# A change to a kernel

A Trainium2 kernel in raw Bass. Each change is traced through the code before it is run; then its result is given, and at the end why.

## The inputs

From the reference program:

~~~python
kernel_name = 'mk_conv_seq_d2_conv_nchw256_d025b5'
~~~

The reference program's inputs, by name, type and shape:

~~~text
x: float32 [2, 256, 64, 64]
L0_conv_mask: float32 [2, 1, 32, 32]
L0_conv_Wq: float32 [256, 256]
L0_conv_bq: float32 [256]
L0_conv_Wk: float32 [256, 256]
L0_conv_bk: float32 [256]
L0_conv_Wv: float32 [256, 256]
L0_conv_bv: float32 [256]
L0_conv_Wf: float32 [256, 512]
L0_conv_bf: float32 [256]
L1_conv_edge_w: float32 [256, 1, 3, 3]
L1_conv_edge_gamma: float32 [256]
L1_conv_edge_beta: float32 [256]
L1_conv_edge_mean: float32 [256]
L1_conv_edge_var: float32 [256]
L1_conv_fc1_w: float32 [16, 256]
L1_conv_fc2_w: float32 [256, 16]
L1_conv_fusion_w: float32 [256, 512]
L1_conv_fusion_b: float32 [256]
L1_conv_bn1_gamma: float32 [256]
L1_conv_bn1_beta: float32 [256]
L1_conv_bn1_mean: float32 [256]
L1_conv_bn1_var: float32 [256]
L1_conv_deform_w: float32 [256, 1, 3, 3]
L1_conv_balance_w: float32 [256, 256]
L1_conv_balance_b: float32 [256]
L1_conv_bn2_gamma: float32 [256]
L1_conv_bn2_beta: float32 [256]
L1_conv_bn2_mean: float32 [256]
L1_conv_bn2_var: float32 [256]
~~~

## The kernel

This version passes the check below. Parts that the changes do not touch are left out, as marked.

~~~python
from contextlib import ExitStack
import concourse.bass as bass
from concourse import mybir
F32 = mybir.dt.float32
F32R = mybir.dt.float32r
ALU = mybir.AluOpType
ACT = mybir.ActivationFunctionType
AX = mybir.AxisListType
P = 128
B, C, HH, WW = 2, 256, 64, 64
N = HH * WW
CT = C // P
HEADS = 8
HD = C // HEADS
QS = float(HD) ** -0.5
CH = 512
NCH = N // CH
MT = N // P
PAIRS = B * HEADS // 2
UNITS = PAIRS * NCH
ROWS = CH // WW
PW = WW + 2
PR = HH + 2
SPLIT = 3 * HD
NSUB = CH // P
MB = N // CH
MAXMM = 2 * NSUB * MB
EPS = 1e-5
HID = C // 16
TAPS = 9
VEC = ["bq", "bk", "bf", "edge_gamma", "edge_beta", "edge_mean", "edge_var", "fusion_b",
       "bn1_gamma", "bn1_beta", "bn1_mean", "bn1_var", "balance_b",
       "bn2_gamma", "bn2_beta", "bn2_mean", "bn2_var"]
NVEC = len(VEC)
NORMS = [("edge", None), ("bn1", "fusion_b"), ("bn2", "balance_b")]
WEIGHTS = [("wq", CT, CT), ("wk", CT, CT), ("wv", CT, CT), ("wf", CT, 2 * CT), ("fu", CT, 2 * CT), ("ba", CT, CT)]
def setup_phase(nc, dram, keep):
    blocks = [(w, ot, kt) for w, ots, kts in WEIGHTS for ot in range(ots) for kt in range(kts)]
    with ExitStack() as ctx:
        sb = lambda name, shape, dt=F32: ctx.enter_context(nc.sbuf_tensor(name, shape, dt))
        sem = lambda name: ctx.enter_context(nc.semaphore(name))
# ... lines 42 to 52 left out
        ps = [ctx.enter_context(nc.psum_tensor(f"ps{i}", [P, CH], F32)) for i in range(4)]
# ... lines 54 to 65 left out
        def _(sp):
            for w, ots, kts in WEIGHTS:
                sp.dma_start(raw[w][:, :, :], dram[w].rearrange("(t p) k -> p t k", p=P)).then_inc(loaded, 16)
            sp.dma_start(raw_fc1[:, :], dram["fc1"]).then_inc(loaded, 16)
            sp.dma_start(raw_fc2[:, :, :], dram["fc2"].rearrange("(t p) k -> p t k", p=P)).then_inc(loaded, 16)
            for i, v in enumerate(VEC):
                sp.dma_start(raw_vec[CT * i:CT * i + CT, :], dram[v].rearrange("(t p) -> t p", p=P)).then_inc(loaded, 16)
            sp.dma_start(taps[:, :, :], dram["edge_w"].rearrange("(t p) a h w -> p t (a h w)", p=P)).then_inc(loaded, 16)
            sp.dma_start(keep["dtaps"][:, :, :],
                         dram["deform_w"].rearrange("(t p) a h w -> p t (a h w)", p=P)).then_inc(loaded, 16)
            sp.dma_start(keep["bv"][:, :], dram["bv"].rearrange("(a k) -> a k", a=1).broadcast_to((P, C))).then_inc(loaded, 16)
        @block.gpsimd
        def _(pool):
            ident = keep["ident"]
            nc.gpsimd.memset(ident[:, :], 0.0).then_inc(ident_zero, 1)
            pool.wait_ge(ident_zero, 1)
            nc.gpsimd.affine_select(out=ident[:, :], in_=ident[:, :], compare_op=ALU.not_equal, fill=1.0,
                                    base=0, pattern=[[-1, P]], channel_multiplier=1).then_inc(ident_ready, 1)
        n_turned = 1 + len(blocks) + 2 * CT
        def turned_io(i):
# ... lines 86 to 94 left out
            return raw_fc2[:, t - CT, :], keep["fc2"][:, (t - CT) * P:(t - CT + 1) * P], P, HID
        @block.tensor
        def _(pe):
            pe.wait_ge(ident_ready, 1)
            pe.wait_ge(loaded, 16 * n_loads)
            for i in range(n_turned):
                src, _, rows, cols = turned_io(i)
                if i >= 4:
                    pe.wait_ge(copied, i - 3)
                nc.tensor.transpose(ps[i % 4][0:cols, 0:rows], src, keep["ident"][0:rows, 0:rows]).then_inc(turned, 1)
        @block.scalar
        def _(act):
            act.wait_ge(var_ready, 1)
            nc.scalar.activation(root[:, :], vare[:, :], ACT.Sqrt).then_inc(root_ready, 1)
        @block.vector
        def _(dve):
            n = [0]
            def link(ins):
                n[0] += 1
                ins.then_inc(step, 1)
                dve.wait_ge(step, n[0])
            def take(i):
                _, dst, rows, cols = turned_io(i)
                dve.wait_ge(turned, i + 1)
                nc.vector.tensor_copy(dst, ps[i % 4][0:cols, 0:rows]).then_inc(copied, 1)
            take(0)
            dve.wait_ge(copied, 1)
            col = lambda name: vec[:, VEC.index(name), :]
            link(nc.vector.tensor_scalar(keep["bqs"][:, 0, :], col("bq"), QS, None, ALU.mult))
            link(nc.vector.tensor_copy(keep["bqs"][:, 1, :], col("bk")))
            for j, (norm, _) in enumerate(NORMS):
                link(nc.vector.tensor_scalar(vare[:, CT * j:CT * j + CT], col(f"{norm}_var"), EPS, None, ALU.add))
            nc.vector.memset(t0[:, :], 1.5).then_inc(var_ready, 1)
            dve.wait_ge(root_ready, 1)
            link(nc.vector.reciprocal(inv[:, :], root[:, :]))
            link(nc.vector.tensor_tensor(t0[:, :], inv[:, :], inv[:, :], ALU.mult))
            link(nc.vector.tensor_tensor(t1[:, :], t0[:, :], vare[:, :], ALU.mult))
            link(nc.vector.tensor_scalar(t0[:, :], t1[:, :], -0.5, 1.5, ALU.mult, ALU.add))
            link(nc.vector.tensor_tensor(t1[:, :], t0[:, :], inv[:, :], ALU.mult))
            for j, (norm, bias) in enumerate(NORMS):
                s = keep["nscale"][:, j, :]
                o = keep["nshift"][:, j, :]
                tj = t0[:, CT * j:CT * j + CT]
                link(nc.vector.tensor_tensor(s, t1[:, CT * j:CT * j + CT], col(f"{norm}_gamma"), ALU.mult))
                link(nc.vector.tensor_tensor(tj, s, col(f"{norm}_mean"), ALU.mult))
                link(nc.vector.tensor_tensor(o, col(f"{norm}_beta"), tj, ALU.subtract))
                if bias:
                    link(nc.vector.tensor_tensor(tj, s, col(bias), ALU.mult))
                    link(nc.vector.tensor_tensor(o, o, tj, ALU.add))
            dve.wait_ge(ident_ready, 1)
            dve.wait_ge(loaded, 16 * n_loads)
            for t in range(CT):
                for k in range(TAPS):
                    nc.vector.tensor_scalar(keep["diag"][:, t, k, :], keep["ident"][:, :], taps[:, t, k:k + 1],
                                            None, ALU.mult)
            for i in range(1, n_turned):
                take(i)
def project_phase(nc, dram, keep, scratch):
    with ExitStack() as ctx:
        sb = lambda name, shape, dt=F32: ctx.enter_context(nc.sbuf_tensor(name, shape, dt))
        sem = lambda name: ctx.enter_context(nc.semaphore(name))
# ... lines 156 to 160 left out
        pq = [ctx.enter_context(nc.psum_tensor(f"pq{k}", [P, CH], F32)) for k in range(4)]
        pv = [ctx.enter_context(nc.psum_tensor(f"pvp{k}", [P, 2, C], F32)) for k in range(2)]
# ... lines 163 to 171 left out
        v_stored = sem("v_stored")
        block = ctx.enter_context(nc.Block())
        STEPS = B * NCH
        STORES = 16
        x_rows = dram["x"].rearrange("b (t p) h w -> p (b t) (h w)", p=P)
        @block.sync
        def _(sp):
            sp.sem_inc(qk_stored, 16 * STORES)
            sp.sem_inc(v_stored, 16)
            def load(b, c, p):
                sp.dma_start(x[p][:, :, :], x_rows[:, bass.ds(b * CT, CT), bass.ds(c * CH, CH)]).then_inc(x_loaded[p], 16)
            def store(b, c, n):
                sp.wait_ge(high_ready, 4 * n + 4)
                sp.wait_ge(low_ready, 4 * (n + 1) + 4)
                for part, src in enumerate((high, low)):
                    for t in range(CT):
                        for hpl in range(2):
                            g = b * (HEADS // 2) + t * 2 + hpl
                            sp.dma_start(scratch["q"][bass.ds(g * NCH + c, 1), part, :, :].rearrange("a r n -> (a r) n"),
                                         src[64 * hpl:64 * hpl + 64, t, :].bitcast(F32)).then_inc(qk_stored, 16)
                            sp.dma_start(scratch["k"][bass.ds((g * 2 + part) * 64, 64), bass.ds(c * CH, CH)],
                                         src[64 * hpl:64 * hpl + 64, CT + t, :].bitcast(F32)).then_inc(qk_stored, 16)
                sp.wait_ge(v_copied, 2 * (n + 1) + 2)
                sp.dma_start(scratch["v"][:, bass.ds(b * HEADS, HEADS), bass.ds(c * NSUB * HD, NSUB * HD)],
                             v1[:, :, :, :].rearrange("p h m d -> p h (m d)")).then_inc(v_stored, 16)
            load(0, 0, 0)
            load(0, 1, 1)
            with sp.Fori(0, B) as b:
                with sp.Fori(0, NCH // 2 - 1) as c2:
                    for p in range(2):
                        n = b * NCH + c2 * 2 + p
                        store(b, c2 * 2 + p, n)
                        sp.wait_ge(x_used, n + 1)
                        load(b, c2 * 2 + p + 2, p)
                for p in range(2):
                    c = NCH - 2 + p
                    n = b * NCH + c
                    store(b, c, n)
                    sp.wait_ge(x_used, n + 1)
                    load(B - 1, p, p)
            sp.wait_ge(qk_stored, 16 * STORES * (STEPS + 1))
            sp.wait_ge(v_stored, 16 * (STEPS + 1))
            for p in range(2):
                sp.wait_ge(x_loaded[p], 16 * (STEPS // 2 + 1))
        @block.tensor
        def _(pe):
            with pe.Fori(0, STEPS // 2) as i2:
                for p in range(2):
                    n = i2 * 2 + p
                    pe.wait_ge(x_loaded[p], 16 * i2 + 16)
                    pe.wait_ge(full_ready, 4 * (n + 1))
                    for k in range(4):
                        w = keep["wq" if k < 2 else "wk"]
                        ot = k % 2
                        for kt in range(CT):
                            mm = nc.tensor.matmul(pq[k][:, :], w[:, kt, ot * P:(ot + 1) * P], x[p][:, kt, :],
                                                  start=(kt == 0), stop=(kt == CT - 1))
                        mm.then_inc(qk_ready, 1)
                    pe.wait_ge(v_copied, 2 * (n + 1))
                    for j in range(2):
                        for s in range(2):
                            m = 2 * j + s
                            for kt in range(CT):
                                mm = nc.tensor.matmul(pv[j][:, s, :], x[p][:, kt, m * P:(m + 1) * P],
                                                      keep["wv"][:, kt, :],
                                                      start=(s == 0 and kt == 0), stop=(kt == CT - 1),
                                                      skip_group_check=True)
                        mm.then_inc(v_ready, 1)
                        if j == 1:
                            pe.drain().then_inc(x_used, 1)
        @block.scalar
        def _(act):
            act.sem_inc(full_ready, 4)
            with act.Fori(0, STEPS) as n:
                act.wait_ge(low_ready, 4 * (n + 1))
                for k in range(4):
                    act.wait_ge(qk_ready, 4 * n + k + 1)
                    nc.scalar.activation(full[:, k, :], pq[k][:, :], ACT.Identity, scale=QS if k < 2 else 1.0,
                                         bias=keep["bqs"][:, k // 2, k % 2:k % 2 + 1]).then_inc(full_ready, 1)
        @block.vector
        def _(dve):
            dve.sem_inc(v_copied, 2)
            with dve.Fori(0, STEPS) as n:
                dve.wait_ge(qk_stored, 16 * STORES * (n + 1))
                for k in range(4):
                    dve.wait_ge(full_ready, 4 * (n + 1) + k + 1)
                    nc.vector.tensor_copy(high[:, k, :], full[:, k, :]).then_inc(high_ready, 1)
                dve.wait_ge(v_stored, 16 * (n + 1))
                for j in range(2):
                    dve.wait_ge(v_ready, 2 * n + j + 1)
                    for s in range(2):
                        ins = nc.vector.tensor_tensor(
                            v1[:, :, 2 * j + s, :], pv[j][:, s, :].rearrange("p (h d) -> p h d", h=HEADS),
                            keep["bv"][:, :].rearrange("p (h d) -> p h d", h=HEADS), ALU.add)
                    ins.then_inc(v_copied, 1)
        @block.gpsimd
        def _(pool):
            pool.sem_inc(low_ready, 4)
            with pool.Fori(0, STEPS) as n:
                pool.wait_ge(qk_stored, 16 * STORES * (n + 1))
                for k in range(4):
                    pool.wait_ge(high_ready, 4 * n + k + 1)
                    nc.gpsimd.tensor_tensor(low[:, k, :], full[:, k, :], high[:, k, :].bitcast(F32),
                                            ALU.subtract).then_inc(low_ready, 1)
GROUPS = [3, 3, 2, 3, 3, 3, 3, 2, 3, 3]
GROUP_END = [sum(GROUPS[:k + 1]) for k in range(len(GROUPS))]
PLAIN = MT - sum(GROUPS)
ADDS = sum(GROUPS) - len(GROUPS)
QUADS = MT // 2
SUMS = (len(GROUPS) + PLAIN) // 2
SUM_STEP = [9, 14, 20, 25]
SUM_BUFS = 5
RING = 8
V_LAG = 3
T_ONE, T_QUAD, T_REDUCE, T_HANDOVER = 0.215, 1.0, 0.6, 0.1
TAKE_NUM, TAKE_DEN, INVERT = 2, 6, 24
T_BETWEEN = {TAKE_NUM: 0.65, TAKE_DEN: 0.65, INVERT: 0.15}
def attention_phase(nc, keep, scratch):
    with ExitStack() as ctx:
        sb = lambda name, shape, dt=F32: ctx.enter_context(nc.sbuf_tensor(name, shape, dt))
        sem = lambda name: ctx.enter_context(nc.semaphore(name))
        kk = [sb(f"keys{p}", [SPLIT + 1, 2, N], F32R) for p in range(2)]
        vv = [sb(f"values{p}", [P, 2, MT, HD]) for p in range(2)]
        qq = [sb(f"queries{p}", [SPLIT + 1, 2, CH], F32R) for p in range(2)]
        prob = [sb(f"prob{r}", [P, 2, CH]) for r in range(RING)]
        psum = [sb(f"prob_sum{r}", [P, 2, CH]) for r in range(SUM_BUFS)]
        ones = sb("ones", [P, HD])
        bmax = sb("block_max", [P, 2 * NSUB, MB])
        nmax = sb("negated_max", [P, 2 * NSUB], F32R)
        ident_r = sb("ident_r", [P, P], F32R)
        warm = sb("exp_warm", [P, 1])
        num_even = sb("num_even", [2 * HD, CH])
        den_even = sb("den_even", [2 * HD, CH])
        num = sb("num", [2 * HD, CH])
        den = sb("den", [2 * HD, CH])
        dcol = sb("den_col", [P, 2 * CH // P])
        rcol = sb("rec_col", [P, 2 * CH // P])
        rec = sb("rec", [2 * HD, CH])
        fuse = sb("fuse", [2 * HD, CH])
        st = [ctx.enter_context(nc.psum_tensor(f"st{i}", [P, 2, CH], F32)) for i in range(2)]
        mx = [ctx.enter_context(nc.psum_tensor(f"mx{i}", [P, CH], F32)) for i in range(2)]
        acc = ctx.enter_context(nc.psum_tensor("acc", [P, CH], F32))
        dacc = ctx.enter_context(nc.psum_tensor("dacc", [P, CH], F32))
        kv_loaded = [sem(f"kv_loaded{p}") for p in range(2)]
        q_loaded = [sem(f"q_loaded{p}") for p in range(2)]
        consts = sem("constants_ready")
        scores = sem("scores_ready")
        exp_done = sem("exp_done")
        added = sem("group_added")
        v_done = sem("v_products_done")
        sums_done = sem("sum_products_done")
        mx_ready = sem("max_block_ready")
        mx_taken = sem("max_block_taken")
        nmax_ready = sem("negated_max_ready")
        mrow_ready = sem("max_row_ready")
# ... lines 327 to 337 left out
        fuse_stored = sem("fuse_stored")
        block = ctx.enter_context(nc.Block())
        KV_INC = 16 * 8
        Q_INC = 16 * 6
        @block.sync
        def _(sp):
            sp.sem_inc(den_stored, 16)
            sp.sem_inc(fuse_stored, 16)
            def load_kv(g, p):
                for h in range(2):
                    for r, part in enumerate((0, 1, 0)):
                        row = (g * 2 + part) * 64 + h * HD
                        sp.dma_start(kk[p][r * HD:(r + 1) * HD, h, :].bitcast(F32),
                                     scratch["k"][bass.ds(row, HD), :]).then_inc(kv_loaded[p], 16)
                    sp.dma_start(vv[p][:, h, :, :].rearrange("p m d -> p (m d)"),
                                 scratch["v"][:, bass.ds(g * 2 + h, 1), :].rearrange("p a k -> p (a k)")
                                 ).then_inc(kv_loaded[p], 16)
            def load_q(u, p):
                for h in range(2):
                    for r, part in enumerate((0, 0, 1)):
                        sp.dma_start(qq[p][r * HD:(r + 1) * HD, h, :].bitcast(F32),
                                     scratch["q"][bass.ds(u, 1), part, h * HD:(h + 1) * HD, :].rearrange("a r n -> (a r) n")
                                     ).then_inc(q_loaded[p], 16)
# ... lines 361 to 369 left out
                sp.wait_ge(rcol_stored, 16 * (v + 1))
                sp.wait_ge(fuse_ready, v + 1)
                for h in range(2):
                    sp.dma_start(rec[HD * h:HD * (h + 1), :], row[:, h * CH:(h + 1) * CH].broadcast_to((HD, CH))
                                 ).then_inc(rec_loaded, 16)
                sp.wait_ge(fuse_ready, v + 2)
                sp.dma_start(scratch["fuse"][bass.ds(v, 1), :, :].rearrange("a r n -> (a r) n"), fuse[:, :]
                             ).then_inc(fuse_stored, 16)
            def step(i, p):
                sp.wait_ge(scores, MT * (i + 1))
                load_q(i + 2, p)
                finish(i)
            load_q(0, 0)
            load_kv(0, 0)
            load_q(1, 1)
            load_kv(1, 1)
            def steps(g, upto):
                with sp.Fori(0, upto) as c2:
                    for p in range(2):
                        step(g * NCH + c2 * 2 + p, p)
            steps(0, NCH // 2)
            with sp.Fori(1, PAIRS // 2) as g2:
                for odd in range(2):
                    g = g2 * 2 - 1 + odd
                    sp.wait_ge(v_done, QUADS * (g * NCH + 1))
                    load_kv(g + 1, odd)
                    steps(g, NCH // 2)
            steps(PAIRS - 1, NCH // 2 - 1)
            finish(UNITS - 2)
            finish(UNITS - 1)
            sp.wait_ge(fuse_stored, 16 * (UNITS + 1))
        @block.tensor
        def _(pe):
            pe.sem_inc(v_done, QUADS)
            pe.sem_inc(sums_done, SUMS)
            def score(p, gp, s, h):
                mm = nc.tensor.matmul(st[s % 2][:, h, :], kk[gp][:, h, s * P:(s + 1) * P], qq[p][:, h, :],
                                      start=True, stop=True)
                if h == 1:
                    mm.then_inc(scores, 1)
            def max_block(v, p, gp, j):
                pe.wait_ge(mx_taken, MAXMM * v + j + 1)
                hn, blk = j // MB, j % MB
                h, ns = hn // NSUB, hn % NSUB
                nc.tensor.matmul(mx[j % 2][:, :], qq[p][0:SPLIT, h, ns * P:(ns + 1) * P],
                                 kk[gp][0:SPLIT, h, blk * CH:(blk + 1) * CH],
                                 start=True, stop=True).then_inc(mx_ready, 1)
            def max_rows(v):
                pe.wait_ge(nmax_ready, v + 1)
                for h in range(2):
                    for ns in range(NSUB):
                        i = h * NSUB + ns
                        mm = nc.tensor.matmul(mx[h][:, ns * P:(ns + 1) * P], nmax[:, i:i + 1].broadcast_to((P, P)),
                                              ident_r[:, :], start=(ns == 0), stop=True, skip_group_check=True)
                mm.then_inc(mrow_ready, 1)
            def values(u, gp, q):
                if q == 0:
                    pe.wait_ge(num_ready, u + 1)
                pe.wait_ge(exp_done, MT * u + 2 * q + 2)
                for a in range(2):
                    for h in range(2):
                        i = 2 * a + h
                        mm = nc.tensor.matmul(acc[HD * i:HD * (i + 1), :], vv[gp][:, h, 2 * q + a, :],
                                              prob[(2 * q + a) % RING][:, h, :], start=(q == 0), stop=(q == QUADS - 1))
                mm.then_inc(v_done, 1)
            def sums(u, i):
                if i == 0:
                    pe.wait_ge(den_ready, u + 1)
                k = 2 * i
                if k < len(GROUPS):
                    pe.wait_ge(added, ADDS * (u + 1) + GROUP_END[k + 1] - (k + 2))
                    src = [psum[(k + a) % SUM_BUFS] for a in range(2)]
                else:
                    t = GROUP_END[-1] + k - len(GROUPS)
                    pe.wait_ge(exp_done, MT * u + t + 2)
                    src = [prob[(t + a) % RING] for a in range(2)]
                for a in range(2):
                    for h in range(2):
                        n = 2 * a + h
                        mm = nc.tensor.matmul(dacc[HD * n:HD * (n + 1), :], ones[:, :], src[a][:, h, :],
                                              start=(i == 0), stop=(i == SUMS - 1))
                mm.then_inc(sums_done, 1)
            def unit(u, p, gp, ahead):
                now, reduced, free, block_no = 0.0, 0.0, [0.0, 0.0], 0
                def pace(t, early=0.0):
                    nonlocal now, reduced, block_no
                    now += t
                    while ahead and block_no < MAXMM and free[block_no % 2] <= now + early:
                        max_block(u + 1, 1 - p, ahead[0], block_no)
                        now = max(now, free[block_no % 2]) + T_ONE
                        reduced = max(now, reduced) + T_REDUCE + T_BETWEEN.get(block_no, 0.0)
                        free[block_no % 2] = reduced + T_HANDOVER
                        block_no += 1
                for w, value in (ahead[1] if ahead else ()):
                    pe.wait_ge(w, value)
                for s in range(MT - 2):
                    pe.wait_ge(exp_done, MT * u + s + 1)
                    for h in range(2):
                        score(p, gp, s + 2, h)
                        pace(T_ONE)
                    if s % 2 and s >= V_LAG:
                        pace(0.0, 0.2)
                        values(u, gp, (s - V_LAG) // 2)
                        pace(T_QUAD)
                    if s in SUM_STEP:
                        pace(0.0, 0.2)
                        sums(u, SUM_STEP.index(s))
                        pace(T_QUAD)
                if ahead:
                    for j in range(block_no, MAXMM):
                        max_block(u + 1, 1 - p, ahead[0], j)
                values(u, gp, QUADS - 2)
                sums(u, SUMS - 2)
                if ahead:
                    max_rows(u + 1)
                sums(u, SUMS - 3)
                values(u, gp, QUADS - 1)
                if ahead:
                    pe.wait_ge(mrow_set, 2 * (u + 1) + 2)
                    pe.wait_ge(exp_done, MT * u + MT - 1)
                    for h in range(2):
                        score(1 - p, ahead[0], 0, h)
                sums(u, SUMS - 1)
                if ahead:
                    pe.wait_ge(exp_done, MT * u + MT)
                    for h in range(2):
                        score(1 - p, ahead[0], 1, h)
            def pair(g2, gp, more):
                g = g2 * 2 + gp
                nq = lambda c2: Q_INC * (g * (NCH // 2) + c2 + 1)
                with pe.Fori(0, NCH // 2 - 1) as c2:
                    unit(g * NCH + c2 * 2, 0, gp, (gp, [(q_loaded[1], nq(c2))]))
                    unit(g * NCH + c2 * 2 + 1, 1, gp, (gp, [(q_loaded[0], nq(c2 + 1))]))
                c2 = NCH // 2 - 1
                unit(g * NCH + c2 * 2, 0, gp, (gp, [(q_loaded[1], nq(c2))]))
                nk = KV_INC * (g2 + 1 + gp)
                unit(g * NCH + c2 * 2 + 1, 1, gp,
                     (1 - gp, [(q_loaded[0], nq(c2 + 1)), (kv_loaded[1 - gp], nk)]) if more else None)
            pe.wait_ge(consts, 4)
            pe.wait_ge(q_loaded[0], Q_INC)
            pe.wait_ge(kv_loaded[0], KV_INC)
            for j in range(MAXMM):
                max_block(0, 0, 0, j)
            max_rows(0)
            pe.wait_ge(mrow_set, 2)
            for s in range(2):
                for h in range(2):
                    score(0, 0, s, h)
            with pe.Fori(0, PAIRS // 2 - 1) as g2:
                pair(g2, 0, True)
                pair(g2, 1, True)
            pair(PAIRS // 2 - 1, 0, True)
            pair(PAIRS // 2 - 1, 1, False)
        @block.scalar
        def _(act):
            def rows(v, p):
                act.wait_ge(mrow_ready, v + 1)
                nc.scalar.copy(qq[p][SPLIT:SPLIT + 1, 0, :], mx[0][SPLIT:SPLIT + 1, :]).then_inc(mrow_set, 1)
            def halves(v):
                act.wait_ge(num_ready, v + 1)
                act.wait_ge(v_done, QUADS * (v + 2))
                nc.scalar.copy(num_even[:, :], acc[0:2 * HD, :]).then_inc(num_half, 1)
                act.wait_ge(den_ready, v + 1)
                act.wait_ge(sums_done, SUMS * (v + 2))
                nc.scalar.copy(den_even[:, :], dacc[0:2 * HD, :]).then_inc(den_half, 1)
            def unit(u, p, prev=True, ahead=True):
                for s in range(MT):
                    act.wait_ge(scores, MT * u + s + 1)
                    if s >= RING:
                        act.wait_ge(v_done, QUADS * (u + 1) + (s - RING) // 2 + 1)
                        k = sum(e <= s - RING for e in GROUP_END)
                        act.wait_ge(added, ADDS * (u + 1) + GROUP_END[k] - (k + 1))
                    elif s >= RING - PLAIN:
                        act.wait_ge(v_done, QUADS * (u + 1) - (RING - 2 - s) // 2)
                        act.wait_ge(sums_done, SUMS * (u + 1))
                    else:
                        act.wait_ge(v_done, QUADS * (u + 1) - (RING - 1 - s) // 2)
                        act.wait_ge(added, ADDS * (u + 1))
                    nc.scalar.activation(prob[s % RING][:, :, :], st[s % 2][:, :, :], ACT.Exp).then_inc(exp_done, 1)
                    if s == 1 and prev:
                        halves(u - 1)
                    if s == MT - 3 and ahead:
                        rows(u + 1, 1 - p)
            act.wait_ge(consts, 4)
            nc.scalar.activation(warm[:, :], ones[:, 0:1], ACT.Exp)
            rows(0, 0)
            unit(0, 0, prev=False)
            with act.Fori(0, UNITS // 2 - 1) as u2:
                unit(u2 * 2 + 1, 1)
                unit(u2 * 2 + 2, 0)
            unit(UNITS - 1, 1, ahead=False)
            halves(UNITS - 1)
        @block.vector
        def _(dve):
            dve.sem_inc(mx_taken, 2)
            dve.sem_inc(num_ready, 1)
            dve.sem_inc(den_ready, 1)
            def take_num(v):
                dve.wait_ge(num_half, v + 1)
                dve.wait_ge(fuse_ready, v + 1)
                nc.vector.tensor_tensor(num[:, :], acc[2 * HD:4 * HD, :], num_even[:, :], ALU.add).then_inc(num_ready, 1)
            def take_den(v):
                dve.wait_ge(den_half, v + 1)
                dve.wait_ge(den_stored, 16 * (v + 1))
                nc.vector.tensor_tensor(den[:, :], dacc[2 * HD:4 * HD, :], den_even[:, :], ALU.add).then_inc(den_ready, 1)
            def invert(v):
                dve.wait_ge(dcol_loaded, 16 * (v + 1))
                nc.vector.reciprocal(rcol[:, :], dcol[:, :]).then_inc(rcol_ready, 1)
            def maxima(v, p, prev):
                for j in range(MAXMM):
                    dve.wait_ge(mx_ready, MAXMM * v + j + 1)
                    nc.vector.tensor_reduce(bmax[:, j // MB, j % MB:j % MB + 1], mx[j % 2][:, :], AX.X,
                                            ALU.max).then_inc(mx_taken, 1)
                    if prev is not None:
                        if j == TAKE_NUM:
                            take_num(prev)
                        if j == TAKE_DEN:
                            take_den(prev)
                        if j == INVERT:
                            invert(prev)
                dve.wait_ge(mx_taken, MAXMM * v + MAXMM + 2)
                nc.vector.tensor_reduce(nmax[:, :], bmax[:, :, :], AX.X, ALU.max, negate=True).then_inc(nmax_ready, 1)
                dve.wait_ge(mrow_ready, v + 1)
                nc.vector.tensor_copy(qq[p][SPLIT:SPLIT + 1, 1, :], mx[1][SPLIT:SPLIT + 1, :]).then_inc(mrow_set, 1)
            for p in range(2):
                nc.vector.memset(kk[p][SPLIT:SPLIT + 1, :, :].bitcast(F32), 1.0).then_inc(consts, 1)
            nc.vector.memset(ones[:, :], 1.0).then_inc(consts, 1)
            nc.vector.tensor_copy(ident_r[:, :], keep["ident"][:, :]).then_inc(consts, 1)
            maxima(0, 0, None)
            maxima(1, 1, None)
            with dve.Fori(1, UNITS // 2) as v2:
                maxima(v2 * 2, 0, v2 * 2 - 2)
                maxima(v2 * 2 + 1, 1, v2 * 2 - 1)
            for v in (UNITS - 2, UNITS - 1):
                take_num(v)
                take_den(v)
                invert(v)
        @block.gpsimd
        def _(pool):
            pool.sem_inc(added, ADDS)
            pool.sem_inc(fuse_ready, 1)
            def scale(v):
                pool.wait_ge(num_ready, v + 2)
                pool.wait_ge(rec_loaded, 32 * (v + 1))
                pool.wait_ge(fuse_stored, 16 * (v + 1))
                nc.gpsimd.tensor_tensor(fuse[:, :], num[:, :], rec[:, :], ALU.mult).then_inc(fuse_ready, 1)
            def unit(u, prev=True):
                for k, size in enumerate(GROUPS):
                    first = GROUP_END[k] - size
                    dst = psum[k % SUM_BUFS]
                    if k >= SUM_BUFS:
                        pool.wait_ge(sums_done, SUMS * (u + 1) + (k - SUM_BUFS) // 2 + 1)
                    else:
                        pool.wait_ge(sums_done, SUMS * u + (len(GROUPS) - SUM_BUFS + k) // 2 + 1)
                    for i in range(1, size):
                        n = ADDS * (u + 1) + first - k + i
                        pool.wait_ge(exp_done, MT * u + first + i + 1)
                        if i > 1:
                            pool.wait_ge(added, n - 1)
                        a = prob[first % RING] if i == 1 else dst
                        nc.gpsimd.tensor_tensor(dst[:, :, :], a[:, :, :], prob[(first + i) % RING][:, :, :],
                                                ALU.add).then_inc(added, 1)
                    if k == 5 and prev:
                        scale(u - 1)
            unit(0, prev=False)
            with pool.Fori(1, UNITS) as u:
                unit(u)
            scale(UNITS - 1)
def image_phase(nc, dram, keep, scratch, out):
    with ExitStack() as ctx:
        sb = lambda name, shape, dt=F32: ctx.enter_context(nc.sbuf_tensor(name, shape, dt))
        sem = lambda name: ctx.enter_context(nc.semaphore(name))
# ... lines 642 to 659 left out
        bank = [ctx.enter_context(nc.psum_tensor(f"bank{i}", [P, CH], F32)) for i in range(8)]
# ... lines 661 to 682 left out
        stored = [sem(f"stored{p}") for p in range(2)]
        block = ctx.enter_context(nc.Block())
        XF_INC = 16 * (1 + HEADS // 2)
        x_rows = dram["x"].rearrange("b (t p) h w -> p (b t) (h w)", p=P)
        out_rows = out.rearrange("b (t p) h w -> p (b t) (h w)", p=P)
        def inner(t, ot, c, rows=ROWS, dy=1, dx=1):
            return t[:, ot, bass.ds(c * ROWS + dy, rows), dx:dx + WW]
        as_rows = lambda ap: ap.rearrange("p (r w) -> p r w", w=WW)
        @block.sync
        def _(sp):
            with sp.Fori(0, B) as b:
                sp.wait_ge(y_ready, 2 * NCH * b)
                sp.dma_start(m32[:, :, :].rearrange("p h w -> p (h w)"),
                             dram["mask"].rearrange("b a h w -> (b a) (h w)")[bass.ds(b, 1), :].broadcast_to((P, 1024))
                             ).then_inc(mask_loaded, 16)
                with sp.Fori(0, NCH // 2) as c2:
                    for p in range(2):
                        n = b * (NCH // 2) + c2
                        c = c2 * 2 + p
                        if p == 0:
                            sp.wait_ge(y_ready, 2 * NCH * b + 4 * c2)
                        sp.dma_start(xf[p][:, 0:CT, :], x_rows[:, bass.ds(b * CT, CT), bass.ds(c * CH, CH)]
                                     ).then_inc(xf_loaded[p], 16)
                        for g in range(HEADS // 2):
                            sp.dma_start(xf[p][64 * (g % 2):64 * (g % 2) + 64, CT + g // 2, :],
                                         scratch["fuse"][bass.ds((b * (HEADS // 2) + g) * NCH + c, 1), :, :]
                                         .rearrange("a r n -> (a r) n")).then_inc(xf_loaded[p], 16)
                with sp.Fori(0, NCH // 2) as c2:
                    for p in range(2):
                        c = c2 * 2 + p
                        sp.wait_ge(res_ready, 2 * (b * NCH + c) + 2)
                        sp.dma_start(out_rows[:, bass.ds(b * CT, CT), bass.ds(c * CH, CH)], last[p][:, :, :]
                                     ).then_inc(stored[p], 16)
            for p in range(2):
                sp.wait_ge(stored[p], 16 * B * NCH // 2)
        @block.tensor
        def _(pe):
            pe.wait_ge(borders, 2)
            with pe.Fori(0, B) as b:
                with pe.Fori(0, NCH // 2) as c2:
                    for p in range(2):
# ... lines 724 to 727 left out
                        for ot in range(CT):
                            for kt in range(2 * CT):
                                mm = nc.tensor.matmul(bank[2 * p + ot][:, :], keep["wf"][:, kt, ot * P:(ot + 1) * P],
                                                      xf[p][:, kt, :], start=(kt == 0), stop=(kt == 2 * CT - 1))
                            mm.then_inc(hybrid, 1)
                pe.wait_ge(sum_ready, 2 * b + 2)
                for kt in range(CT):
                    mm = nc.tensor.matmul(bank[4][0:HID, 0:1], keep["fc1"][:, kt, :], ysum[:, kt:kt + 1],
                                          start=(kt == 0), stop=(kt == CT - 1))
                mm.then_inc(hid_mm, 1)
                pe.wait_ge(hid_ready, b + 1)
                for ot in range(CT):
                    mm = nc.tensor.matmul(bank[5][:, ot:ot + 1], keep["fc2"][:, ot * P:(ot + 1) * P], hid[:, :],
                                          start=(ot == 0), stop=True, skip_group_check=True)
                mm.then_inc(z_ready, 1)
                with pe.Fori(0, NCH // 2) as c2:
                    for p in range(2):
# ... lines 745 to 748 left out
                        for ct in range(CT):
                            for k in range(TAPS):
                                mm = nc.tensor.matmul(as_rows(bank[ct][:, :]), keep["diag"][:, ct, k, :],
                                                      inner(y, ct, c, dy=k // 3, dx=k % 3),
                                                      start=(k == 0), stop=(k == TAPS - 1))
                            mm.then_inc(edge_mm, 1)
                        pe.wait_ge(o1_ready, 2 * n)
                        pe.wait_ge(edge_ready, 2 * n + 2)
                        for ot in range(CT):
                            for kt in range(CT):
                                nc.tensor.matmul(as_rows(bank[2 + ot][:, :]), fus[:, kt, ot * P:(ot + 1) * P],
                                                 inner(y, kt, c), start=(kt == 0), stop=False)
                            for kt in range(CT):
                                mm = nc.tensor.matmul(as_rows(bank[2 + ot][:, :]),
                                                      keep["fu"][:, CT + kt, ot * P:(ot + 1) * P],
                                                      as_rows(edge[p][:, kt, :]), start=False, stop=(kt == CT - 1))
                            mm.then_inc(fus_mm, 1)
                with pe.Fori(0, NCH // 2) as c2:
                    for p in range(2):
# ... lines 768 to 772 left out
                        for ot in range(CT):
                            for kt in range(CT):
                                mm = nc.tensor.matmul(bank[4 + 2 * p + ot][:, :], keep["ba"][:, kt, ot * P:(ot + 1) * P],
                                                      dw[:, kt, bass.ds(c * CH, CH)],
                                                      start=(kt == 0), stop=(kt == CT - 1))
                            mm.then_inc(bal_mm, 1)
        @block.scalar
        def _(act):
            with act.Fori(0, B) as b:
                act.wait_ge(hid_mm, b + 1)
                nc.scalar.activation(hid[:, :], bank[4][0:HID, 0:1], ACT.Relu, scale=1.0 / N).then_inc(hid_ready, 1)
                act.wait_ge(z_ready, b + 1)
                nc.scalar.activation(nexp[:, :], bank[5][:, 0:CT], ACT.Exp, scale=-1.0).then_inc(nexp_ready, 1)
                with act.Fori(0, NCH // 2) as c2:
                    for p in range(2):
                        n = b * NCH + c2 * 2 + p
                        c = c2 * 2 + p
                        for ct in range(CT):
                            act.wait_ge(edge_mm, 2 * n + ct + 1)
                            nc.scalar.activation(edge[p][:, ct, :], bank[ct][:, :], ACT.Relu,
                                                 scale=keep["nscale"][:, 0, ct:ct + 1],
                                                 bias=keep["nshift"][:, 0, ct:ct + 1]).then_inc(edge_ready, 1)
                        for ot in range(CT):
                            act.wait_ge(fus_mm, 2 * n + ot + 1)
                            nc.scalar.activation(inner(o1, ot, c), as_rows(bank[2 + ot][:, :]), ACT.Identity,
                                                 scale=keep["nscale"][:, 1, ot:ot + 1],
                                                 bias=keep["nshift"][:, 1, ot:ot + 1]).then_inc(o1_ready, 1)
                with act.Fori(0, NCH // 2) as c2:
                    for p in range(2):
                        n = b * NCH + c2 * 2 + p
                        act.wait_ge(stored[p], 16 * (b * (NCH // 2) + c2))
                        for ot in range(CT):
                            act.wait_ge(bal_mm, 2 * n + ot + 1)
                            nc.scalar.activation(last[p][:, ot, :], bank[4 + 2 * p + ot][:, :], ACT.Identity,
                                                 scale=keep["nscale"][:, 2, ot:ot + 1],
                                                 bias=keep["nshift"][:, 2, ot:ot + 1]).then_inc(last_ready, 1)
        @block.gpsimd
        def _(pool):
            nc.gpsimd.memset(y[:, :, :, :].rearrange("p t r w -> p (t r w)"), 0.0).then_inc(borders, 1)
            nc.gpsimd.memset(o1[:, :, :, :].rearrange("p t r w -> p (t r w)"), 0.0).then_inc(borders, 1)
        @block.vector
        def _(dve):
            NM = 10
            def upsample(b):
                n = [0]
                def link(ins):
                    n[0] += 1
                    ins.then_inc(mstep, 1)
                    if n[0] < NM:
                        dve.wait_ge(mstep, b * NM + n[0])
# ... lines 823 to 839 left out
            with dve.Fori(0, B) as b:
# ... lines 841 to 874 left out
                def deform(c, last_c):
                    n = b * NCH + c
                    dve.wait_ge(o1_ready, 2 * n + (2 if last_c else 4))
                    for k in range(TAPS):
                        for ct in range(CT):
# ... lines 880 to 900 left out
def build(nc, dram, out):
    with ExitStack() as ctx:
        sb = lambda name, shape: ctx.enter_context(nc.sbuf_tensor(name, shape, F32))
# ... lines 904 to 917 left out
        scratch = {
            "q": nc.dram_tensor("q_scratch", [UNITS, 2, 64, CH], F32).ap(),
            "k": nc.dram_tensor("k_scratch", [PAIRS * 2 * 64, N], F32).ap(),
            "v": nc.dram_tensor("v_scratch", [P, B * HEADS, MT * HD], F32).ap(),
            "den": nc.dram_tensor("den_scratch", [UNITS, 2 * CH], F32).ap(),
            "rec": nc.dram_tensor("rec_scratch", [UNITS, 2 * CH], F32).ap(),
            "fuse": nc.dram_tensor("fuse_scratch", [UNITS, 2 * HD, CH], F32).ap(),
# ... lines 925 to 929 left out
_INS = {
# ... lines 931 to 940 left out
def kernel(**inputs):
# ... lines 942 to 947 left out
    for short, name in _INS.items():
        a = _np.ascontiguousarray(inputs[name])
        arrays[f"in_{name}"] = a
        dram[short] = nc.dram_tensor(f"in_{name}", a.shape, _mybir.dt.from_np(a.dtype), kind="ExternalInput").ap()
    out = nc.dram_tensor("out_dram", (B, C, HH, WW), F32, kind="ExternalOutput").ap()
# ... lines 953 to 956 left out
~~~

## The check

Each version is built for the chip and then run in the instruction-level simulator with its race detector on. The run must end, and the outputs must be finite and agree with the reference within bounds. A version can fail by a data race, a semaphore race, a deadlock, NaN or inf, wrong values, a read of memory that it has not written, or a refusal by the build. The simulator fills memory that was never written with NaN and refuses most reads of bytes that still belong to an earlier tile. The race detector takes semaphore waits and drains, with what follows from them, as order. Queue order serves between TensorE's matmuls and transposes, except in the row-tile case below; on another engine it does not order a compute instruction's write after an earlier compute instruction's read, whatever the distance. It also counts as data races, when nothing orders them, two engines on one PSUM bank and 32-partition quadrant, reads included; two matmuls from different row tiles of one tiling mode into one bank and quadrant; and two Pool instructions in which different Q7 cores both read or both write the same 16 partitions, the cores being counted from each operand's start partition. A wait on an engine's compute instruction covers its earlier compute instructions. Most reads of SBUF or PSUM bytes last written under another tensor's name are refused, padding included.

## Change 1, to the kernel above

~~~diff
--- before.py
+++ after.py
@@ -280,10 +280,14 @@
 QUADS = MT // 2
 SUMS = (len(GROUPS) + PLAIN) // 2
 SUM_STEP = [9, 14, 20, 25]
+SUM_ORDER = [0, 1, 2, 3, 5, 4, 6]
+SUM_COUNT = [SUM_ORDER.index(i) + 1 for i in range(SUMS)]
 SUM_BUFS = 5
+BANKS = 3
+TILES = 2 * MT
 RING = 8
 V_LAG = 3
-T_ONE, T_QUAD, T_REDUCE, T_HANDOVER = 0.215, 1.0, 0.6, 0.1
+T_ONE, T_QUAD, T_REDUCE, T_SEEN, T_HANDOVER = 0.215, 1.0, 0.6, 0.2, 0.27
 TAKE_NUM, TAKE_DEN, INVERT = 2, 6, 24
 T_BETWEEN = {TAKE_NUM: 0.65, TAKE_DEN: 0.65, INVERT: 0.15}
 def attention_phase(nc, keep, scratch):
@@ -308,8 +312,8 @@
         rcol = sb("rec_col", [P, 2 * CH // P])
         rec = sb("rec", [2 * HD, CH])
         fuse = sb("fuse", [2 * HD, CH])
-        st = [ctx.enter_context(nc.psum_tensor(f"st{i}", [P, 2, CH], F32)) for i in range(2)]
-        mx = [ctx.enter_context(nc.psum_tensor(f"mx{i}", [P, CH], F32)) for i in range(2)]
+        st = [ctx.enter_context(nc.psum_tensor(f"st{i}", [P, CH], F32)) for i in range(BANKS)]
+        mx = [ctx.enter_context(nc.psum_tensor(f"mx{i}", [P, CH], F32)) for i in range(BANKS)]
         acc = ctx.enter_context(nc.psum_tensor("acc", [P, CH], F32))
         dacc = ctx.enter_context(nc.psum_tensor("dacc", [P, CH], F32))
         kv_loaded = [sem(f"kv_loaded{p}") for p in range(2)]
@@ -376,7 +380,7 @@
                 sp.dma_start(scratch["fuse"][bass.ds(v, 1), :, :].rearrange("a r n -> (a r) n"), fuse[:, :]
                              ).then_inc(fuse_stored, 16)
             def step(i, p):
-                sp.wait_ge(scores, MT * (i + 1))
+                sp.wait_ge(scores, TILES * (i + 1))
                 load_q(i + 2, p)
                 finish(i)
             load_q(0, 0)
@@ -402,16 +406,16 @@
         def _(pe):
             pe.sem_inc(v_done, QUADS)
             pe.sem_inc(sums_done, SUMS)
-            def score(p, gp, s, h):
-                mm = nc.tensor.matmul(st[s % 2][:, h, :], kk[gp][:, h, s * P:(s + 1) * P], qq[p][:, h, :],
-                                      start=True, stop=True)
-                if h == 1:
-                    mm.then_inc(scores, 1)
+            def score(u, p, gp, i):
+                pe.wait_ge(exp_done, TILES * (u + 1) + max(i - BANKS + 1, 0))
+                s, h = i // 2, i % 2
+                nc.tensor.matmul(st[i % BANKS][:, :], kk[gp][:, h, s * P:(s + 1) * P], qq[p][:, h, :],
+                                 start=True, stop=True).then_inc(scores, 1)
             def max_block(v, p, gp, j):
                 pe.wait_ge(mx_taken, MAXMM * v + j + 1)
                 hn, blk = j // MB, j % MB
                 h, ns = hn // NSUB, hn % NSUB
-                nc.tensor.matmul(mx[j % 2][:, :], qq[p][0:SPLIT, h, ns * P:(ns + 1) * P],
+                nc.tensor.matmul(mx[j % BANKS][:, :], qq[p][0:SPLIT, h, ns * P:(ns + 1) * P],
                                  kk[gp][0:SPLIT, h, blk * CH:(blk + 1) * CH],
                                  start=True, stop=True).then_inc(mx_ready, 1)
             def max_rows(v):
@@ -425,7 +429,7 @@
             def values(u, gp, q):
                 if q == 0:
                     pe.wait_ge(num_ready, u + 1)
-                pe.wait_ge(exp_done, MT * u + 2 * q + 2)
+                pe.wait_ge(exp_done, TILES * (u + 1) + 4 * q + 4)
                 for a in range(2):
                     for h in range(2):
                         i = 2 * a + h
@@ -441,7 +445,7 @@
                     src = [psum[(k + a) % SUM_BUFS] for a in range(2)]
                 else:
                     t = GROUP_END[-1] + k - len(GROUPS)
-                    pe.wait_ge(exp_done, MT * u + t + 2)
+                    pe.wait_ge(exp_done, TILES * (u + 1) + 2 * t + 4)
                     src = [prob[(t + a) % RING] for a in range(2)]
                 for a in range(2):
                     for h in range(2):
@@ -450,50 +454,42 @@
                                               start=(i == 0), stop=(i == SUMS - 1))
                 mm.then_inc(sums_done, 1)
             def unit(u, p, gp, ahead):
-                now, reduced, free, block_no = 0.0, 0.0, [0.0, 0.0], 0
+                now, reduced, free, block_no = 0.0, 0.0, [0.0] * BANKS, 0
                 def pace(t, early=0.0):
                     nonlocal now, reduced, block_no
                     now += t
-                    while ahead and block_no < MAXMM and free[block_no % 2] <= now + early:
+                    while ahead and block_no < MAXMM and free[block_no % BANKS] <= now + early:
                         max_block(u + 1, 1 - p, ahead[0], block_no)
-                        now = max(now, free[block_no % 2]) + T_ONE
-                        reduced = max(now, reduced) + T_REDUCE + T_BETWEEN.get(block_no, 0.0)
-                        free[block_no % 2] = reduced + T_HANDOVER
+                        now = max(now, free[block_no % BANKS]) + T_ONE
+                        reduced = max(now + T_SEEN, reduced) + T_REDUCE + T_BETWEEN.get(block_no, 0.0)
+                        free[block_no % BANKS] = reduced + T_HANDOVER
                         block_no += 1
                 for w, value in (ahead[1] if ahead else ()):
                     pe.wait_ge(w, value)
-                for s in range(MT - 2):
-                    pe.wait_ge(exp_done, MT * u + s + 1)
-                    for h in range(2):
-                        score(p, gp, s + 2, h)
+                for s in range(MT - 1):
+                    for i in range(2 * s + BANKS, min(2 * s + BANKS + 2, TILES)):
+                        score(u, p, gp, i)
                         pace(T_ONE)
                     if s % 2 and s >= V_LAG:
-                        pace(0.0, 0.2)
                         values(u, gp, (s - V_LAG) // 2)
                         pace(T_QUAD)
                     if s in SUM_STEP:
-                        pace(0.0, 0.2)
                         sums(u, SUM_STEP.index(s))
                         pace(T_QUAD)
                 if ahead:
                     for j in range(block_no, MAXMM):
                         max_block(u + 1, 1 - p, ahead[0], j)
                 values(u, gp, QUADS - 2)
-                sums(u, SUMS - 2)
+                sums(u, SUM_ORDER[-3])
                 if ahead:
                     max_rows(u + 1)
-                sums(u, SUMS - 3)
+                sums(u, SUM_ORDER[-2])
                 values(u, gp, QUADS - 1)
                 if ahead:
                     pe.wait_ge(mrow_set, 2 * (u + 1) + 2)
-                    pe.wait_ge(exp_done, MT * u + MT - 1)
-                    for h in range(2):
-                        score(1 - p, ahead[0], 0, h)
-                sums(u, SUMS - 1)
-                if ahead:
-                    pe.wait_ge(exp_done, MT * u + MT)
-                    for h in range(2):
-                        score(1 - p, ahead[0], 1, h)
+                    for i in range(BANKS):
+                        score(u + 1, 1 - p, ahead[0], i)
+                sums(u, SUM_ORDER[-1])
             def pair(g2, gp, more):
                 g = g2 * 2 + gp
                 nq = lambda c2: Q_INC * (g * (NCH // 2) + c2 + 1)
@@ -512,9 +508,8 @@
                 max_block(0, 0, 0, j)
             max_rows(0)
             pe.wait_ge(mrow_set, 2)
-            for s in range(2):
-                for h in range(2):
-                    score(0, 0, s, h)
+            for i in range(BANKS):
+                score(0, 0, 0, i)
             with pe.Fori(0, PAIRS // 2 - 1) as g2:
                 pair(g2, 0, True)
                 pair(g2, 1, True)
@@ -533,23 +528,26 @@
                 act.wait_ge(sums_done, SUMS * (v + 2))
                 nc.scalar.copy(den_even[:, :], dacc[0:2 * HD, :]).then_inc(den_half, 1)
             def unit(u, p, prev=True, ahead=True):
-                for s in range(MT):
-                    act.wait_ge(scores, MT * u + s + 1)
-                    if s >= RING:
-                        act.wait_ge(v_done, QUADS * (u + 1) + (s - RING) // 2 + 1)
-                        k = sum(e <= s - RING for e in GROUP_END)
-                        act.wait_ge(added, ADDS * (u + 1) + GROUP_END[k] - (k + 1))
-                    elif s >= RING - PLAIN:
-                        act.wait_ge(v_done, QUADS * (u + 1) - (RING - 2 - s) // 2)
-                        act.wait_ge(sums_done, SUMS * (u + 1))
-                    else:
-                        act.wait_ge(v_done, QUADS * (u + 1) - (RING - 1 - s) // 2)
-                        act.wait_ge(added, ADDS * (u + 1))
-                    nc.scalar.activation(prob[s % RING][:, :, :], st[s % 2][:, :, :], ACT.Exp).then_inc(exp_done, 1)
-                    if s == 1 and prev:
+                for i in range(TILES):
+                    s, h = i // 2, i % 2
+                    act.wait_ge(scores, TILES * u + i + 1)
+                    if h == 0:
+                        if s >= RING:
+                            act.wait_ge(v_done, QUADS * (u + 1) + (s - RING) // 2 + 1)
+                            k = sum(e <= s - RING for e in GROUP_END)
+                            act.wait_ge(added, ADDS * (u + 1) + GROUP_END[k] - (k + 1))
+                        elif s >= RING - PLAIN:
+                            act.wait_ge(v_done, QUADS * (u + 1) - (RING - 1 - s) // 2)
+                            act.wait_ge(sums_done, SUMS * u + SUM_COUNT[SUMS - 1 - (RING - 1 - s) // 2])
+                        else:
+                            act.wait_ge(v_done, QUADS * (u + 1) - (RING - 1 - s) // 2)
+                            act.wait_ge(added, ADDS * (u + 1))
+                    nc.scalar.activation(prob[s % RING][:, h, :], st[i % BANKS][:, :], ACT.Exp).then_inc(exp_done, 1)
+                    if i == BANKS - 1 and prev:
                         halves(u - 1)
-                    if s == MT - 3 and ahead:
-                        rows(u + 1, 1 - p)
+                if ahead:
+                    rows(u + 1, 1 - p)
+            act.sem_inc(exp_done, TILES)
             act.wait_ge(consts, 4)
             nc.scalar.activation(warm[:, :], ones[:, 0:1], ACT.Exp)
             rows(0, 0)
@@ -561,7 +559,7 @@
             halves(UNITS - 1)
         @block.vector
         def _(dve):
-            dve.sem_inc(mx_taken, 2)
+            dve.sem_inc(mx_taken, BANKS)
             dve.sem_inc(num_ready, 1)
             dve.sem_inc(den_ready, 1)
             def take_num(v):
@@ -578,7 +576,7 @@
             def maxima(v, p, prev):
                 for j in range(MAXMM):
                     dve.wait_ge(mx_ready, MAXMM * v + j + 1)
-                    nc.vector.tensor_reduce(bmax[:, j // MB, j % MB:j % MB + 1], mx[j % 2][:, :], AX.X,
+                    nc.vector.tensor_reduce(bmax[:, j // MB, j % MB:j % MB + 1], mx[j % BANKS][:, :], AX.X,
                                             ALU.max).then_inc(mx_taken, 1)
                     if prev is not None:
                         if j == TAKE_NUM:
@@ -587,7 +585,7 @@
                             take_den(prev)
                         if j == INVERT:
                             invert(prev)
-                dve.wait_ge(mx_taken, MAXMM * v + MAXMM + 2)
+                dve.wait_ge(mx_taken, MAXMM * v + MAXMM + BANKS)
                 nc.vector.tensor_reduce(nmax[:, :], bmax[:, :, :], AX.X, ALU.max, negate=True).then_inc(nmax_ready, 1)
                 dve.wait_ge(mrow_ready, v + 1)
                 nc.vector.tensor_copy(qq[p][SPLIT:SPLIT + 1, 1, :], mx[1][SPLIT:SPLIT + 1, :]).then_inc(mrow_set, 1)
@@ -618,12 +616,12 @@
                     first = GROUP_END[k] - size
                     dst = psum[k % SUM_BUFS]
                     if k >= SUM_BUFS:
-                        pool.wait_ge(sums_done, SUMS * (u + 1) + (k - SUM_BUFS) // 2 + 1)
+                        pool.wait_ge(sums_done, SUMS * (u + 1) + SUM_COUNT[(k - SUM_BUFS) // 2])
                     else:
-                        pool.wait_ge(sums_done, SUMS * u + (len(GROUPS) - SUM_BUFS + k) // 2 + 1)
+                        pool.wait_ge(sums_done, SUMS * u + SUM_COUNT[(len(GROUPS) - SUM_BUFS + k) // 2])
                     for i in range(1, size):
                         n = ADDS * (u + 1) + first - k + i
-                        pool.wait_ge(exp_done, MT * u + first + i + 1)
+                        pool.wait_ge(exp_done, TILES * (u + 1) + 2 * (first + i) + 2)
                         if i > 1:
                             pool.wait_ge(added, n - 1)
                         a = prob[first % RING] if i == 1 else dst
~~~

### Trace

1. The diff, hunk by hunk.
 - Constants: `SUM_ORDER`, `SUM_COUNT`, `BANKS = 3`, `TILES = 64`; the pacing times.
 - PSUM: `st` from 2 tensors of [P,2,CH] to 3 of [P,CH]; `mx` from 2 to 3.
 - SP `step`: waits `scores` in `TILES`.
 - PE `score`: one increment per half tile, its own wait on `exp_done`. `max_block`: `j % BANKS`. `values`, `sums`: `exp_done` counts rescaled.
 - PE `unit`: pacing arrays, score loop, tail order. Prologue: three scores.
 - ACT `unit`: 64 half-tile exps, `halves` at i=2, `rows` after the loop, `sem_inc(exp_done, TILES)`.
 - DVE: `mx_taken` seeded with 3, `mx[j % BANKS]`.
 - Pool: sum waits through `SUM_COUNT`, `exp_done` in `TILES`.

2. Constants. `GROUPS` sums to 28, so PLAIN=4, ADDS=18, SUMS=7, QUADS=16, GROUP_END=[3,6,8,11,14,17,20,22,25,28]. `SUM_COUNT` = [1,2,3,4,6,5,7]. UNITS=64.

3. PSUM space. Each [128,512] fp32 tensor is 2 KiB per partition, one bank: 3 `st` + 3 `mx` + `acc` + `dacc` = 8 banks, exactly the eight the Trainium skill's PSUM page gives. It fits, and every score tile has a bank of its own.

4. Can a score overwrite an unread `st` bank? `pe.wait_ge(exp_done, TILES * (u + 1) + max(i - BANKS + 1, 0))`, with `act.sem_inc(exp_done, TILES)` as seed. At u=0, i=0..2 the wait is 64, met by the seed. At i=3 it is 65, so exp 0 has read bank 0. At i=63 it is 125, so exp 60 has read bank 0. For unit 1, i=0 waits 128, so all 64 exps of unit 0 are done; 64 mod 3 = 1 shifts the rotation, but the full wait covers all three banks. ACT waits `scores >= 64u+i+1`, one increment per score. The pair is exact.

5. Is the seed a semaphore race? It stands on ACT before any exp, and all later increments of `exp_done` are ACT's own, in order. A wait above 64 needs exps, and the seed precedes them in the ACT program. Closed. The peak is 64·65=4160, below the 4352 that `qk_stored` reaches.

6. Tile coverage in PE `unit`: three scores ahead, then s=0 gives i=3,4; s=15 gives 33,34; s=29 gives 61,62; s=30 gives 63 only. Values run at s=3,5,...,29, so q=0..13, then 14 and 15 in the tail. Sums go 0,1,2,3,5,4,6; `start` falls on 0 first and `stop` on 6 last. Each is issued once.

7. Readers of `prob`. `values` q waits 64(u+1)+4q+4: both halves of tiles 2q and 2q+1. Plain sums wait 2t+4: t=28 gives 60 and t=30 gives 64, both tiles whole. Pool waits 2(first+i)+2, the second half of tile first+i. All complete.

8. Does ACT reuse `prob` slots too early? Waits are taken at h=0 and hold for h=1.
 - s=0: v_done ≥ 16(u+1)-3, so thirteen quads of unit u-1, quad 12 (tiles 24, 25) included; all adds done.
 - s=3: -2, quad 13 included.
 - s=4,5: -1, quad 14 (tiles 28, 29); sums ≥ 7u+SUM_COUNT[5]=7u+5. With the seed of 7 that is five sums of unit u-1: 0,1,2,3,5. Sum 5 reads tiles 28, 29.
 - s=6,7: all quads, and 7u+7, sum 6 included.
 - s=8: quad 0 and group 0. s=31: quad 11 and GROUP_END[8]-9=16 adds, which cover tile 23's group.
 Each reader is named by its wait.

9. Pool's `psum` slots. k=5,6 wait count 1 (sum 0, groups 0,1); k=7,8 wait 2 (groups 2,3); k=9 waits 3 (group 4). Next unit: k=0 waits 3 (group 5), k=1,2 wait 4 (groups 6,7), k=3,4 wait 6 (groups 8,9, sum 4, which is issued sixth). The reordered sum is counted correctly.

10. `mx` banks. With seed 3, `mx_taken >= 32v+j+1` means block j-3 has been reduced. At j=0 it guarantees only blocks up to 29 of the previous unit, while bank 0 last held block 30. Is block 30 free? `max_rows` waited `nmax_ready`, which DVE gives after `mx_taken >= 32v+32+3`, all 32 reductions; then PE waits `mrow_set` 2(u+1)+2, after both the ACT copy of `mx[0]` and the DVE copy of `mx[1]`. The next unit's blocks follow that wait. Closed, bank 2 (block 29) included. ACT and DVE read different banks there.

11. Can the new pacing deadlock PE? `values` q=0 at s=3 waits `num_ready`, which needs DVE past block 2. First pace: now=0.215, three free banks; blocks 0,1,2 are issued, free = 1.5, 2.1, 3.35, now=0.86. So block 2 precedes s=3. Block 3 goes at 1.505, block 4 at 2.15. After the quad at s=3 now=3.795: blocks 5 and 6 go. `take_den` at block 6 therefore precedes `sums(0)` at s=9. Later reductions advance about 0.6 apart; block 24 becomes due near 6.13+15·0.6+0.27=15.4. Scores, quads and sums alone reach about 24.7 by the end of s=24, so block 24 is issued before s=25, where group 6, behind Pool's `scale`, is first needed by PE and ACT. In the last unit `ahead` is None and DVE's tail does the takes itself.

12. Is there a cycle between ACT `rows` at the unit's end and PE's tail? ACT finishes tile 63, needing v_done quad 11 and 16 adds, both from earlier work. `rows` then waits `max_rows(u+1)`, which PE issues before the `mrow_set` wait; sums 4 and `values` 15 between them need only adds and exps that precede `rows`. Then scores 0..2 and sum 6. ACT at i=2 enters `halves(u-1)` of its new unit, waiting on that sum 6 and quad 15; PE has no wait on i=3 ahead of them. No cycle.

13. Row 96 of `qq[1-p]`: earlier readers are unit u-1's scores, ahead of `max_rows(u+1)` on PE, which `mrow_ready` covers. SP's `scores >= 64(i+1)` means all 64 scores of unit i, and its max blocks before them, are done before rows 0:96 are reloaded. Part of `finish` is left out, but its visible waits are untouched and it uses none of the renamed counts in the printed lines.

14. Operands: exp reads [128,512] of PSUM and writes an SBUF half, the matmul output is one bank, and Pool touches only SBUF. All are legal by the PSUM page of the Trainium skill.

15. Weighing: no fault was found. The riskiest new access is the three-deep `st` rotation across units, closed by the wait for 64(u+1) exps; next is block 0 onto bank 0 after block 30, closed by `nmax_ready` and `mrow_set`. The forecast is a pass.

Verdict before the run: it passes the check (chance of passing: 91 in 100).

### Result

The version passed the check.

## Why change 1 passed

A near version deadlocked:

~~~text
DeadlockException: Deadlock detected!
simulate(): machine quiescent with 22 timeline(s) still parked — deadlock:
  core 0 I-11273: parked on SemWait { wait: SyncWait { sync_type: semaphore, id: 130, ant_name: Some("max_block_ready"), wait_mode: sem_ge_imm, wait_value: Some(76), wait_reg: None }, receive_overhead_ns: 7 }
  core 0 I-11979: parked on SemWait { wait: SyncWait { sync_type: semaphore, id: 126, ant_name: Some("exp_done"), wait_mode: sem_ge_imm, wait_value: Some(80), wait_reg: None }, receive_overhead_ns: 35 }
[cut]
~~~

From that version to this one:

~~~diff
--- before.py
+++ after.py
@@ -281,4 +281,6 @@
 SUMS = (len(GROUPS) + PLAIN) // 2
 SUM_STEP = [9, 14, 20, 25]
+SUM_ORDER = [0, 1, 2, 3, 5, 4, 6]
+SUM_COUNT = [SUM_ORDER.index(i) + 1 for i in range(SUMS)]
 SUM_BUFS = 5
 BANKS = 3
@@ -479,8 +481,8 @@
                         max_block(u + 1, 1 - p, ahead[0], j)
                 values(u, gp, QUADS - 2)
-                sums(u, SUMS - 2)
+                sums(u, SUM_ORDER[-3])
                 if ahead:
                     max_rows(u + 1)
-                sums(u, SUMS - 3)
+                sums(u, SUM_ORDER[-2])
                 values(u, gp, QUADS - 1)
                 if ahead:
@@ -488,5 +490,5 @@
                     for i in range(BANKS):
                         score(u + 1, 1 - p, ahead[0], i)
-                sums(u, SUMS - 1)
+                sums(u, SUM_ORDER[-1])
             def pair(g2, gp, more):
                 g = g2 * 2 + gp
@@ -536,6 +538,6 @@
                             act.wait_ge(added, ADDS * (u + 1) + GROUP_END[k] - (k + 1))
                         elif s >= RING - PLAIN:
-                            act.wait_ge(v_done, QUADS * (u + 1) - (RING - 2 - s) // 2)
-                            act.wait_ge(sums_done, SUMS * (u + 1) - (RING - 2 - s) // 2)
+                            act.wait_ge(v_done, QUADS * (u + 1) - (RING - 1 - s) // 2)
+                            act.wait_ge(sums_done, SUMS * u + SUM_COUNT[SUMS - 1 - (RING - 1 - s) // 2])
                         else:
                             act.wait_ge(v_done, QUADS * (u + 1) - (RING - 1 - s) // 2)
@@ -615,7 +617,7 @@
                     dst = psum[k % SUM_BUFS]
                     if k >= SUM_BUFS:
-                        pool.wait_ge(sums_done, SUMS * (u + 1) + (k - SUM_BUFS) // 2 + 1)
+                        pool.wait_ge(sums_done, SUMS * (u + 1) + SUM_COUNT[(k - SUM_BUFS) // 2])
                     else:
-                        pool.wait_ge(sums_done, SUMS * u + (len(GROUPS) - SUM_BUFS + k) // 2 + 1)
+                        pool.wait_ge(sums_done, SUMS * u + SUM_COUNT[(len(GROUPS) - SUM_BUFS + k) // 2])
                     for i in range(1, size):
                         n = ADDS * (u + 1) + first - k + i
~~~

The easiest place to break is ACT's `elif s >= RING - PLAIN` branch, which frees `prob` slots 4 to 7 from the previous unit's plain sums. Here s=4,5 wait for 7u+5 (sums 0,1,2,3,5) and s=6,7 for 7u+7, always sums of the previous unit, which PE issues before needing this unit's later exps.

The near version subtracted `(RING - 2 - s) // 2`. At s=7 that is -1 // 2 = -1 by floor division, so it waited for `SUMS * (u + 1) + 1`: sum 0 of the current unit. In unit 0 ACT stops before half tile 14, with `exp_done` at 64+14 = 78. PE issues sum 0 only at s=9, behind score 17, which needs 79. That closes the cycle.

The message agrees: `exp_done` 80 is likely Pool waiting for tile 7 (64+14+2), and `max_block_ready` 76 is DVE at v=1, j=11 (64+11+1). The rule comes from the code: a slot's wait may not name work queued behind its own result.

The `v_done` excess of one at s=7 also stood in the kernel before change 1; quad 0, issued at s=3, met it, and its `sums_done` wait had no subtraction.

On a chip. No chip run of this version is shown, and a pass in the simulator leaves that open.

The trace in hindsight. The forecast was right. Step 8 decided it: it recounted s=4,5 as 7u+5 and s=6,7 as 7u+7.

Step 10 is false in its block count: "32v+j+1", "all 32 reductions", "bank 0 last held block 30". `MAXMM = 2 * NSUB * MB` is 2·4·8 = 64, so the wait is 64v+j+1. At j=0 it covers previous blocks up to 61; bank 0 last held block 63, bank 2 block 62. Step 15's "block 0 onto bank 0 after block 30" repeats the error. The closing waits `nmax_ready` and `mrow_set` still cover all 64.

Step 12's "tile 63" is half tile 63, of tile 31. The pass settles step 11's pacing estimate for the simulator. Step 13 leaned partly on unprinted lines of `finish`.

To carry over. When a slot-reuse wait is derived by floor division over a ring index, evaluate it at the last index: a negative quotient can turn a wait on the previous unit into one on the current unit. Then check whether the awaited instruction is queued behind the waiter's own output.
